# A change to a kernel

A Trainium2 kernel in raw Bass. Each change is traced through the code before it is run; then its result is given, and at the end why.

## The inputs

From the reference program:

~~~python
kernel_name = 'mk_conv_preact_d1_conv_nhwc256_90a124'
_drawn_inputs = setup_inputs
def setup_inputs(seed: int = 0):
    np.random.seed(seed)
    _w = jnp.asarray
    def _rec_inputs():
        import jax
        import jax.numpy as jnp
        _gk = jax.random.key(seed)
        x = -0.0003929 + 0.9999 * jax.random.normal(jax.random.fold_in(_gk, 1), (16, 64, 64, 256), jnp.float32)
        return x
    x = _rec_inputs()
    def _L0_conv_setup():
        import jax, jax.numpy as jnp
        import numpy as np
        B, H, W, C = (16, 64, 64, 256)
        key = jax.random.key(seed)
        k1, k2, k3 = jax.random.split(key, 3)
        x = jax.random.normal(k1, (B, H, W, C), dtype=jnp.float32)
        W_qkv = jax.random.normal(k2, (C, 3 * C), dtype=jnp.float32) / np.sqrt(C)
        W_out = jax.random.normal(k3, (C, C), dtype=jnp.float32) / np.sqrt(C)
        b_out = jnp.zeros((C,), dtype=jnp.float32)
        return {'x': x, 'W_qkv': W_qkv, 'W_out': W_out, 'b_out': b_out}
    _L0_conv_all = _L0_conv_setup()
    _L0_conv_in = {k: v for k, v in _L0_conv_all.items() if k in ('W_qkv', 'W_out', 'b_out', )}
    del _L0_conv_all
    return {
        "x": x,
        "L0_conv_W_qkv": _L0_conv_in["W_qkv"],
        "L0_conv_W_out": _L0_conv_in["W_out"],
        "L0_conv_b_out": _L0_conv_in["b_out"],
    }
def setup_inputs(seed=0):
    import zlib
    import numpy as np
    out = dict(_drawn_inputs(seed))
    spreads = {'L0_conv_b_out': (0.0, 0.1)}
    factors = {}
    for name, (base, spread) in spreads.items():
        noise = np.random.default_rng([zlib.crc32(name.encode()), seed]).standard_normal(out[name].shape)
        drawn = base * np.exp(spread * noise) if base else spread * noise
        out[name] = jnp.asarray(drawn.astype(out[name].dtype))
    for name, factor in factors.items():
        out[name] = (out[name] * factor).astype(out[name].dtype)
    return out
~~~

## The kernel

This version passes the check below. Parts that the changes do not touch are left out, as marked.

~~~python
from contextlib import ExitStack
import concourse.bass as bass
from concourse import mybir
ALU = mybir.AluOpType
ACT = mybir.ActivationFunctionType
AX_X = mybir.AxisListType.X
F32 = mybir.dt.float32
F32R = mybir.dt.float32r
P = 128
GROUPS = 32
EPS = 1e-5
TILES = 4
CH = TILES * P
NCH = 8
HALF = NCH // 2
DOUBLED = (0, 1, 2)
EMIT_ORDER = (3, 4, 5, 6, 7, 0, 1, 2)
X_SLOTS = 4
E_SLOTS = 3
S_SLOTS = 4
O_SLOTS = 2
XS_AFTER = {0: (4, 8), 2: (8, 12), 3: (12, 16)}
FIRST_XT = (8, 11, 15)
def build(nc: bass.Bass, xt: bass.AP, xn: bass.AP, w: bass.AP, b_out: bass.AP, out: bass.AP):
    B, _, _, CB, _ = xt.shape
    C = CB * P
    GC = C // GROUPS
    assert CB == 2 and xt.shape[1] == NCH and P % GC == 0 and B % 4 == 0 and B >= 8
    xt_chunks = xt.rearrange("b j p c n -> (b j) p (c n)")
    xt_halves = xt.rearrange("b j p c n -> (b j) p c n")
    xn_chunks = xn.rearrange("b j p t c -> (b j) p (t c)")
    out_chunks = out.rearrange("b j h p n -> (b j) p h n")
    with ExitStack() as ctx:
        def sb(name, shape, dt=F32):
            return ctx.enter_context(nc.sbuf_tensor(name, shape, dt))
        def psum(name, shape):
            return ctx.enter_context(nc.psum_tensor(name, shape, F32))
        def sem(name):
            return ctx.enter_context(nc.semaphore(name))
        XT = NCH + len(DOUBLED)
        xt_hi = sb("xt_hi", [P, XT, CB, CH], F32R)
        with nc.sbuf_tensor("xt_raw", [P, XT, CB, CH], F32) as xt_raw:
            pass
        xt_lo = sb("xt_lo", [P, XT, CB, CH], F32R)
        with nc.sbuf_tensor("e_raw", [P, NCH, TILES, C], F32) as e_raw:
            pass
        e_lo = sb("e_lo", [P, NCH, TILES, C], F32R)
        e_hi = sb("e_hi", [P, E_SLOTS, TILES, C], F32R)
        x_hi = sb("x_hi", [P, X_SLOTS, TILES, C + 2], F32R)
        with nc.sbuf_tensor("x_raw", [P, X_SLOTS, TILES, C], F32) as x_raw:
# ... lines 51 to 53 left out
        with nc.sbuf_tensor("w_setup", [P, 2, CB, C], F32) as w_setup:
# ... lines 55 to 59 left out
        with nc.sbuf_tensor("u_last", [P, CB, C], F32) as u_last:
            pass
        wk_lo = sb("wk_lo", [P, CB, C], F32R)
        with nc.sbuf_tensor("wq_t", [P, CB, C], F32) as wq_t:
# ... lines 64 to 75 left out
        grp = sb("grp", [P, P])
        mx = sb("mx", [P, C])
        with nc.sbuf_tensor("acc", [P, CB, C], F32) as acc:
# ... lines 79 to 83 left out
        with nc.sbuf_tensor("u_sb", [P, CB, C], F32) as u_sb:
# ... lines 85 to 89 left out
        mv = sb("mv", [P, CB, 2])
        dev = sb("dev", [P, CB])
        var2 = sb("var2", [P, CB])
        var_eps = sb("var_eps", [P, CB])
        neg_mean = sb("neg_mean", [P, 2, CB])
        rstd = sb("rstd", [P, 2, CB])
        m_blk = sb("m_blk", [P, 2, CB])
# ... lines 97 to 100 left out
        z0 = sb("z0", [P, CB])
        z = sb("z", [P, CB])
        rz = sb("rz", [P, CB])
        b_mean = sb("b_mean", [P, CB])
        bias = sb("bias", [P, CB])
        ps_k = psum("ps_k", [P, 2, 2, 2 * C])
        ps_g0 = psum("ps_g0", [P, CB, CH])
        ps_e = psum("ps_e", [P, CB, CH])
        ps_g = (ps_g0, ps_e)
        wk_loaded = sem("wk_loaded")
        wvo_loaded = sem("wvo_loaded")
        wq_loaded = sem("wq_loaded")
        b_loaded = sem("b_loaded")
        xt_loaded = [sem(f"xt_loaded{j}") for j in range(NCH)]
        x_loaded = [sem(f"x_loaded{s}") for s in range(X_SLOTS)]
        xs_loaded = [sem(f"xs_loaded{s}") for s in range(S_SLOTS)]
        stored = [sem(f"stored{s}") for s in range(O_SLOTS)]
        filled = sem("filled")
        consts_ready = sem("consts_ready")
# ... lines 120 to 122 left out
        mv_ready = sem("mv_ready")
        mean_ps = sem("mean_ps")
        mean_read = sem("mean_read")
        var2_ready = sem("var2_ready")
        var_ps = sem("var_ps")
        var_eps_ready = sem("var_eps_ready")
        rstd_ready = sem("rstd_ready")
        wk_hi_ready = sem("wk_hi_ready")
# ... lines 131 to 137 left out
        max_done = sem("max_done")
        t_ps = sem("t_ps")
        m_blk_ready = sem("m_blk_ready")
        bc_ps = sem("bc_ps")
        m_all_ready = sem("m_all_ready")
        dm_ready = sem("dm_ready")
        alpha_ready = sem("alpha_ready")
        sub_done = sem("sub_done")
        e_ready = sem("e_ready")
        e_hi_ready = sem("e_hi_ready")
        e_lo_ready = sem("e_lo_ready")
        g_ps = sem("g_ps")
        acc0_ready = sem("acc0_ready")
        z0_ready = sem("z0_ready")
        z_ready = sem("z_ready")
        rz_ready = sem("rz_ready")
        acc_hi_ready = sem("acc_hi_ready")
        acc_lo_ready = sem("acc_lo_ready")
        u_hi_ready = sem("u_hi_ready")
# ... lines 157 to 164 left out
        m_full_ready = sem("m_full_ready")
        m_lo_ready = sem("m_lo_ready")
        b_mean_ready = sem("b_mean_ready")
        bias_ps = sem("bias_ps")
        bias_ready = sem("bias_ready")
        e_ps = sem("e_ps")
        o_ready = sem("o_ready")
        def slot(j, parity):
            return NCH + DOUBLED.index(j) if parity and j in DOUBLED else j
        def images(engine, period):
            for b in range(B):
                period(b, b % 2, b < B - 1, b < B - 2)
        def combined(b):
            return (u_sb, m_hi, m_lo) if b < B - 1 else (u_last, wk_hi, wk_lo)
        def late(b, u, h):
            return b == B - 2 and CB * u + h >= CB * NCH - 3
        LATE = ((NCH - 2, 1), (NCH - 1, 0), (NCH - 1, 1))
        block = ctx.enter_context(nc.Block())
        @block.sync
        def _(sp):
            def row(ap, n):
                return ap[bass.ds(n, 1)].rearrange("a p n -> (a p) n")
            def load_xt(b, parity, j):
                sp.dma_start(xt_raw[:, slot(j, parity)].rearrange("p c n -> p (c n)"),
                             row(xt_chunks, b * NCH + j)).then_inc(xt_loaded[j], 16)
            def load_x(b, j):
                sp.dma_start(x_raw[:, j % X_SLOTS].rearrange("p t c -> p (t c)"),
                             row(xn_chunks, b * NCH + j)).then_inc(x_loaded[j % X_SLOTS], 16)
            def load_xs(b, q):
                src = xt_halves[bass.ds(b * NCH + q // CB, 1)][:, :, q % CB, :].rearrange("a p n -> (a p) n")
                sp.dma_start(xs[:, q % S_SLOTS, :], src).then_inc(xs_loaded[q % S_SLOTS], 16)
            def store(b, u):
                sp.wait_ge(o_ready, b * (CB * NCH) + CB * u + CB)
                sp.dma_start(out_chunks[bass.ds(b * NCH + EMIT_ORDER[u], 1)].rearrange("a p h n -> (a p) h n"),
                             o_stage[:, u % O_SLOTS]).then_inc(stored[u % O_SLOTS], 16)
# ... lines 200 to 202 left out
            for i, to in ((2, wv_t), (3, wo)):
                sp.dma_start(to, w[:, i]).then_inc(wvo_loaded, 16)
            for q in range(S_SLOTS):
                load_xs(1, q)
            sp.dma_start(wq_t[:], w[:, 1]).then_inc(wq_loaded, 16)
            sp.dma_start(b_col[:], b_out).then_inc(b_loaded, 16)
            for q in range(S_SLOTS, CB * NCH):
# ... lines 210 to 213 left out
                if q in FIRST_XT:
                    j = FIRST_XT.index(q)
                    sp.wait_ge(xt_hi_ready, j + 1)
                    load_xt(1, 1, j)
            def period(b, parity, more, more2):
                for j in range(X_SLOTS, NCH):
                    sp.wait_ge(g_ps, b * NCH + (j - X_SLOTS + 1))
                    load_x(b, j)
                if not more:
                    for u in range(LATE[0][0], NCH):
                        store(b - 1, u)
                if more2:
                    for q in range(S_SLOTS):
                        sp.wait_ge(bn_done, b * (NCH * CB) + 2 * NCH * CB - S_SLOTS + q + 1)
                        load_xs(b + 2, q)
                if more:
                    for j in range(X_SLOTS):
                        sp.wait_ge(g_ps, b * NCH + (j + NCH - X_SLOTS + 1))
                        load_x(b + 1, j)
                for u, j in enumerate(EMIT_ORDER):
                    if more2 or (more and j not in DOUBLED):
                        sp.wait_ge(e_ps, b * (CB * NCH) + CB * u + CB)
                        if j in DOUBLED:
                            load_xt(b + 2, parity, j)
                        else:
                            load_xt(b + 1, 1 - parity, j)
                    if not late(b, u, CB - 1):
                        store(b, u)
                    if more2 and u in XS_AFTER:
                        for q in range(*XS_AFTER[u]):
                            sp.wait_ge(bn_done, b * (NCH * CB) + 2 * NCH * CB + q - S_SLOTS + 1)
                            load_xs(b + 2, q)
# ... lines 246 to 249 left out
        def _(pool):
            nc.gpsimd.memset(one_col[:], 1.0).then_inc(consts_ready, 1)
            nc.gpsimd.memset(neg_half[:], -0.5).then_inc(consts_ready, 1)
            nc.gpsimd.memset(x_hi[:].bitcast(F32)[:, :, :, C:C + 2], 1.0).then_inc(consts_ready, 1)
            nc.gpsimd.memset(zero_eye[:], 0.0).then_inc(filled, 1)
            pool.wait_ge(filled, 1)
            nc.gpsimd.affine_select(out=ident, in_=ident, compare_op=ALU.not_equal, fill=1.0, base=0,
                                    pattern=[[-1, P]], channel_multiplier=1).then_inc(consts_ready, 1)
            nc.gpsimd.memset(grp[:], 1.0 / GC).then_inc(filled, 1)
            pool.wait_ge(filled, 2)
            g3 = grp[:].rearrange("p (g i) -> p g i", i=GC)
            nc.gpsimd.affine_select(out=g3, in_=g3, compare_op=ALU.is_ge, fill=0.0, base=0,
                                    pattern=[[-GC, P // GC], [0, GC]], channel_multiplier=1).then_inc(filled, 1)
            pool.wait_ge(filled, 3)
            nc.gpsimd.affine_select(out=g3, in_=g3, compare_op=ALU.is_ge, fill=0.0, base=GC - 1,
                                    pattern=[[GC, P // GC], [0, GC]], channel_multiplier=-1).then_inc(consts_ready, 1)
            def xt_low(b, parity, j, first=False):
                pool.wait_ge(xt_hi_ready, b * NCH + (j + 1))
                if first:
                    pool.wait_ge(bn_done, CB * (j + 1))
                s = slot(j, parity)
                nc.gpsimd.tensor_tensor(xt_lo[:, s], xt_raw[:, s], xt_hi[:, s].bitcast(F32),
                                        ALU.subtract).then_inc(xt_lo_ready, 1)
            def x_low(b, j):
                pool.wait_ge(x_hi_ready, b * NCH + (j + 1))
                s = j % X_SLOTS
                nc.gpsimd.tensor_tensor(x_lo[:, s], x_raw[:, s], x_hi[:, s, :, 0:C].bitcast(F32),
                                        ALU.subtract).then_inc(x_lo_ready, 1)
            def rstd_of(b, parity):
                pool.wait_ge(var_eps_ready, b + 1)
                nc.gpsimd.tensor_tensor(rstd[:, parity], var_eps[:], neg_half[:], ALU.pow).then_inc(rstd_ready, 1)
            for j in range(5):
                xt_low(0, 0, j, first=True)
            rstd_of(0, 0)
            pool.wait_ge(wk_ready, 1)
            for j in range(5, NCH):
                xt_low(0, 0, j, first=True)
            for j in range(X_SLOTS):
                x_low(0, j)
            pool.wait_ge(setup_sb, 3)
            nc.gpsimd.tensor_tensor(wq_lo[:], wq_t[:], wq_hi[:].bitcast(F32), ALU.subtract).then_inc(wq_lo_ready, 1)
            def period(b, parity, more, more2):
                n, np_ = b + 1, 1 - parity
                if more:
                    xt_low(n, np_, 0)
                    rstd_of(n, np_)
                for j in range(HALF, NCH):
                    x_low(b, j)
                if more:
                    pool.wait_ge(wk_ready, n + 1)
                    xt_low(n, np_, 1)
                    pool.wait_ge(u_lo_ready, b * CB + CB)
                    xt_low(n, np_, 2)
                    for j in range(X_SLOTS):
                        x_low(n, j)
                    for j in range(3, NCH):
                        xt_low(n, np_, j)
            images(pool, period)
        @block.tensor
        def _(pe):
            def k_mm(parity, j, t, ws, xs_, c, start, stop):
                return nc.tensor.matmul(ps_k[:, j % 2, t // 2, (t % 2) * C:(t % 2 + 1) * C],
                                        (xt_hi, xt_lo)[xs_][:, slot(j, parity), c, t * P:(t + 1) * P],
                                        (wk_hi, wk_lo)[ws][:, c, :],
                                        start=start, stop=stop, skip_group_check=True)
            def keys_high(b, parity, j, t0, t1):
                if t0 == 0:
                    pe.wait_ge(xt_hi_ready, b * NCH + (j + 1))
                    if j == 0:
                        pe.wait_ge(wk_ready, b + 1)
                    if j >= 2:
                        pe.wait_ge(max_done, b * (TILES * NCH) + TILES * (j - 1))
                for t in range(t0, t1):
                    for ws in (0, 1):
                        for c in range(CB):
                            k_mm(parity, j, t, ws, 0, c, t % 2 == 0 and ws == 0 and c == 0, False)
            def first_keys_high():
                pe.wait_ge(xt_hi_ready, 1)
                for ws in (0, 1):
                    for t in range(TILES):
                        for c in range(CB):
                            if t == 0:
                                pe.wait_ge((wk_hi_ready, wk_ready)[ws], 1)
                            k_mm(0, 0, t, ws, 0, c, t % 2 == 0 and ws == 0 and c == 0, False)
            def keys_low(b, parity, j, t0, t1):
                pe.wait_ge(xt_lo_ready, b * NCH + (j + 1))
                for t in range(t0, t1):
                    for c in range(CB):
                        last = k_mm(parity, j, t, 0, 1, c, False, c == CB - 1)
                    if t % 2 == 1:
                        last.then_inc(k_ps, 1)
            def keys(b, parity, j):
                keys_high(b, parity, j, 0, TILES)
                keys_low(b, parity, j, 0, TILES)
            def keys_tiles(b, parity, j, t0, t1):
                for t in range(t0, t1):
                    keys_high(b, parity, j, t, t + 1)
                    keys_low(b, parity, j, t, t + 1)
            def turn_max(b, blk):
                to = (ps_g0, ps_k[:, 0])[blk]
                pe.wait_ge(max_done, b * (TILES * NCH) + TILES * HALF * (blk + 1))
                for d in range(CB):
                    last = nc.tensor.transpose(to[:, 0, d * P:(d + 1) * P], mx[:, d * P:(d + 1) * P], ident)
                last.then_inc(t_ps, 1)
            def spread_max(b, blk):
                to = (ps_g0, ps_k[:, 0])[blk]
                pe.wait_ge(m_blk_ready, b * 2 + (blk + 1))
                for d in range(CB):
                    last = nc.tensor.matmul(to[:, 1, d * P:(d + 1) * P],
                                            m_blk[:, blk, d:d + 1].broadcast_to([P, P]), ident,
                                            start=(d == 0), stop=True, skip_group_check=True)
                last.then_inc(bc_ps, 1)
            def stats_mean(b):
                pe.wait_ge(mv_ready, b + 1)
                nc.tensor.matmul(ps_k[:, 1, 0, 0:CB], grp[:], mv[:, :, 0], start=True, stop=True).then_inc(mean_ps, 1)
            def stats_var(b):
                pe.wait_ge(var2_ready, b + 1)
                nc.tensor.matmul(ps_k[:, 1, 1, 0:CB], grp[:], var2[:], start=True, stop=True).then_inc(var_ps, 1)
            def gather_high(b, j):
                pe.wait_ge(e_hi_ready, b * NCH + (j + 1))
                if j == 0:
                    pe.wait_ge(sub_done, b * NCH + HALF)
                if j == HALF and not (isinstance(b, int) and b == 0):
                    pe.wait_ge(o_ready, b * (CB * NCH) - (len(LATE) if b == B - 1 else 0))
                pe.wait_ge(x_lo_ready, b * NCH + (j + 1))
                for t in range(TILES):
                    for d in range(CB):
                        w_ = e_hi[:, j % E_SLOTS, t, d * P:(d + 1) * P]
                        nc.tensor.matmul(ps_g[j // HALF][:, d, 0:C + 2], w_, x_hi[:, j % X_SLOTS, t, :],
                                         start=(j % HALF == 0 and t == 0), stop=False, skip_group_check=True)
                        nc.tensor.matmul(ps_g[j // HALF][:, d, 0:C], w_, x_lo[:, j % X_SLOTS, t, :],
                                         start=False, stop=False, skip_group_check=True)
            def gather_low(b, j):
                pe.wait_ge(e_lo_ready, b * NCH + (j + 1))
                for t in range(TILES):
                    for d in range(CB):
                        last = nc.tensor.matmul(ps_g[j // HALF][:, d, 0:C + 2], e_lo[:, j, t, d * P:(d + 1) * P],
                                                x_hi[:, j % X_SLOTS, t, :], start=False,
                                                stop=(j % HALF == HALF - 1 and t == TILES - 1),
                                                skip_group_check=True)
                last.then_inc(g_ps, 1)
            def gather(b, j):
                gather_high(b, j)
                gather_low(b, j)
            def combine_u(b):
                _, hi, _ = combined(b)
                for c in range(CB):
                    for d in range(CB):
                        if c == 0:
                            pe.wait_ge(acc_hi_ready, b * CB + (d + 1))
                            if b == 0 and d == 0:
                                pe.wait_ge(wq_lo_ready, 1)
                        for w_ in (wq_hi, wq_lo):
# ... lines 403 to 427 left out
            def bias_sum(b, parity):
                pe.wait_ge(m_full_ready, b + 1)
                for h in range(CB):
                    for c in range(CB):
                        last = nc.tensor.matmul(ps_g0[:, 0, h:h + 1], m_full[:, c, h * P:(h + 1) * P],
                                                neg_mean[:, parity, c:c + 1], start=(h == 0 and c == 0),
                                                stop=(c == CB - 1), skip_group_check=True)
                last.then_inc(bias_ps, 1)
            def out_psum(b, u, h):
                if late(b, u, h):
                    return (ps_k[:, 1, 0, :], ps_k[:, 1, 1, :], ps_k[:, 0, 0, :])[LATE.index((u, h))]
                return ps_e[:, h, :]
# ... lines 440 to 453 left out
            def emit_low(b, parity, u, h):
                if u == 0 and h == 0:
                    pe.wait_ge(m_lo_ready, b + 1)
                _, _, lo = combined(b)
                s = slot(EMIT_ORDER[u], parity)
                for c in range(CB):
                    last = nc.tensor.matmul(out_psum(b, u, h), lo[:, c, h * P:(h + 1) * P], xt_hi[:, s, c, :],
                                            start=False, stop=(c == CB - 1), skip_group_check=True)
                last.then_inc(e_ps, 1)
            def emit(b, parity, u):
                for h in range(CB):
                    if not late(b, u, h):
                        emit_high(b, parity, u, h)
                        emit_low(b, parity, u, h)
            def emit_late(b, parity, i):
                emit_high(b, parity, *LATE[i])
                emit_low(b, parity, *LATE[i])
# ... lines 471 to 480 left out
            keys_low(0, 0, 0, 0, TILES)
            for j in range(1, HALF):
                keys(0, 0, j)
            pe.wait_ge(wq_loaded, 16)
            for d in range(CB):
                last = nc.tensor.matmul(ps_e[:, 0, 0:C], one_col[:].broadcast_to([P, P]), wq_t[:, d, :],
                                        start=(d == 0), stop=(d == CB - 1))
            last.then_inc(setup_ps, 1)
            pe.wait_ge(wvo_lo_ready, 1)
            turn_max(0, 0)
            keys(0, 0, 4)
            spread_max(0, 0)
            for j in range(5, NCH):
                keys(0, 0, j)
            def period(b, parity, more, more2):
                n, np_ = b + 1, 1 - parity
                gather_high(b, 0)
                turn_max(b, 1)
                if more:
                    stats_mean(n)
                gather_low(b, 0)
                gather_high(b, 1)
                spread_max(b, 1)
                if more:
                    stats_var(n)
                gather_low(b, 1)
                for j in range(2, NCH):
                    gather(b, j)
                if more:
                    keys_tiles(n, np_, 0, 0, 4)
                else:
                    emit_late(b - 1, np_, 0)
                combine_u(b)
                if more:
                    keys_tiles(n, np_, 1, 0, 2)
                else:
                    emit_late(b - 1, np_, 1)
                combine_m(b)
                if more:
                    keys_tiles(n, np_, 1, 2, 4)
                else:
                    emit_late(b - 1, np_, 2)
                emit_high(b, parity, 0, 0)
                bias_sum(b, parity)
                emit_low(b, parity, 0, 0)
                emit_high(b, parity, 0, 1)
                emit_low(b, parity, 0, 1)
                if more:
                    keys(n, np_, 2)
                emit(b, parity, 1)
                for u in range(2, NCH):
                    emit(b, parity, u)
                    if more:
                        if u == 3:
                            turn_max(n, 0)
                        if u < NCH - 1:
                            keys(n, np_, u + 1)
                        if u == 3:
                            spread_max(n, 0)
            images(pe, period)
        @block.scalar
        def _(act):
            def xt_high(b, parity, j):
                act.wait_ge(xt_loaded[j], b * 16 + 16)
                s = slot(j, parity)
                nc.scalar.activation(xt_hi[:, s], xt_raw[:, s], ACT.Copy).then_inc(xt_hi_ready, 1)
            def x_high(b, j):
                act.wait_ge(x_loaded[j % X_SLOTS], b * 32 + 16 * (j // X_SLOTS) + 16)
                s = j % X_SLOTS
                nc.scalar.activation(x_hi[:, s, :, 0:C], x_raw[:, s], ACT.Copy).then_inc(x_hi_ready, 1)
            def keys_out(b, j, h):
                act.wait_ge(k_ps, b * (2 * NCH) + (2 * j + h + 1))
                nc.scalar.activation(e_raw[:, j, 2 * h:2 * h + 2, :].rearrange("p t c -> p (t c)"),
                                     ps_k[:, j % 2, h, :], ACT.Copy).then_inc(k_out, 1)
            def exps(b, j):
                act.wait_ge(sub_done, b * NCH + (j + 1))
                if j >= E_SLOTS:
                    act.wait_ge(g_ps, b * NCH + (j - E_SLOTS + 1))
                nc.scalar.activation(e_hi[:, j % E_SLOTS], e_raw[:, j], ACT.Exp).then_inc(e_hi_ready, 1)
                nc.scalar.activation(e_raw[:, j], e_raw[:, j], ACT.Exp).then_inc(e_ready, 1)
            def scales(b):
                act.wait_ge(dm_ready, b + 1)
                nc.scalar.activation(alpha[:], dm[:], ACT.Exp).then_inc(alpha_ready, 1)
            def wk_high(b, parity):
                act.wait_ge(rstd_ready, b + 1)
                for c in range(CB):
                    last = nc.scalar.activation(wk_hi[:, c, :], wk[:, c, :], ACT.Copy, scale=rstd[:, parity, c:c + 1])
                last.then_inc(wk_hi_ready, 1)
            def acc_high(b):
                act.wait_ge(rz_ready, b + 1)
                for d in range(CB):
                    act.wait_ge(acc_ready, b * CB + (d + 1))
                    nc.scalar.activation(combined(b)[1][:, d, :], acc[:, d, :], ACT.Copy,
                                         scale=rz[:, d:d + 1]).then_inc(acc_hi_ready, 1)
            def u_high(b, parity):
                for c in range(CB):
                    act.wait_ge(u_ready, b * CB + (c + 1))
                    nc.scalar.activation(u_hi[:, c, :], combined(b)[0][:, c, :], ACT.Copy,
                                         scale=rstd[:, parity, c:c + 1]).then_inc(u_hi_ready, 1)
            def emit_half(b, u, h):
                act.wait_ge(e_ps, b * (CB * NCH) + (CB * u + h + 1))
                if u == 0 and h == 0:
                    act.wait_ge(bias_ready, b + 1)
                if h == 0 and (b or u >= O_SLOTS):
                    act.wait_ge(stored[u % O_SLOTS], b * (16 * NCH // O_SLOTS) + 16 * (u // O_SLOTS))
                src = ps_e[:, h, :]
                if late(b, u, h):
                    src = (ps_k[:, 1, 0, :], ps_k[:, 1, 1, :], ps_k[:, 0, 0, :])[LATE.index((u, h))]
                nc.scalar.activation(o_stage[:, u % O_SLOTS, h, :], src, ACT.Identity,
                                     bias=bias[:, h:h + 1]).then_inc(o_ready, 1)
            def emit(b, u):
                for h in range(CB):
                    if not late(b, u, h):
                        emit_half(b, u, h)
            for j in range(NCH):
                xt_high(0, 0, j)
            act.wait_ge(wk_loaded, 16)
            wk_high(0, 0)
            act.wait_ge(consts_ready, 5)
            act.wait_ge(setup_ps, 1)
            nc.scalar.activation(wvo_hi[:], ps_g0[:, :, 0:C], ACT.Copy).then_inc(setup_sb, 1)
            for j in range(X_SLOTS):
                x_high(0, j)
                keys_out(0, j, 0)
                keys_out(0, j, 1)
            act.wait_ge(setup_ps, 2)
            nc.scalar.activation(wq_sum[:], ps_e[:, 0, 0:C], ACT.Copy).then_inc(setup_sb, 1)
            nc.scalar.activation(wq_hi[:], wq_t[:], ACT.Copy).then_inc(setup_sb, 1)
            for j in range(4, NCH):
                keys_out(0, j, 0)
                keys_out(0, j, 1)
                if j >= 5:
                    exps(0, j - 5)
            def period(b, parity, more, more2):
                n, np_ = b + 1, 1 - parity
                if more:
# ... lines 617 to 630 left out
                def both_out(j):
                    if more:
                        keys_out(n, j, 0)
                        keys_out(n, j, 1)
# ... lines 635 to 683 left out
        def _(dve):
            def bn_first(j):
                dve.wait_ge(xt_loaded[j], 16)
                for c in range(CB):
                    nc.vector.bn_stats(bn[:, c, j, :], xt_raw[:, j, c, :]).then_inc(bn_done, 1)
            def bn_half(b, q):
                dve.wait_ge(xs_loaded[q % S_SLOTS], b * (16 * NCH * CB // S_SLOTS) - 16 * NCH * CB // S_SLOTS
                            + 16 * (q // S_SLOTS) + 16)
                if q == 0:
                    dve.wait_ge(mv_ready, b)
                nc.vector.bn_stats(bn[:, q % CB, q // CB, :], xs[:, q % S_SLOTS, :]).then_inc(bn_done, 1)
            def bn_sum(b):
                dve.wait_ge(bn_done, b * (NCH * CB) + NCH * CB)
                nc.vector.memset(wait_holder[:], 0.0)
                for c in range(CB):
                    last = nc.vector.bn_aggr(mv[:, c, :], bn[:, c, :, :].rearrange("p k s -> p (k s)"))
                last.then_inc(mv_ready, 1)
            def mean_of(b, parity):
                dve.wait_ge(mean_ps, b + 1)
                nc.vector.tensor_tensor(dev[:], mv[:, :, 0], ps_k[:, 1, 0, 0:CB], ALU.subtract)
                nc.vector.tensor_scalar(neg_mean[:, parity, :], ps_k[:, 1, 0, 0:CB], -1.0, None,
                                        ALU.mult).then_inc(mean_read, 1)
                dve.wait_ge(mean_read, b + 1)
                for c in range(CB):
                    last = nc.vector.tensor_scalar(var2[:, c:c + 1], dev[:, c:c + 1], dev[:, c:c + 1], mv[:, c, 1:2],
                                                   ALU.mult, ALU.add)
                last.then_inc(var2_ready, 1)
            def var_of(b):
                dve.wait_ge(var_ps, b + 1)
                nc.vector.tensor_scalar(var_eps[:], ps_k[:, 1, 1, 0:CB], EPS, None, ALU.add).then_inc(var_eps_ready, 1)
            def wk_low(b, parity):
                dve.wait_ge(wk_hi_ready, b + 1)
                for c in range(CB):
                    last = nc.vector.scalar_tensor_tensor(out=wk_lo[:, c, :], in0=wk[:, c, :],
                                                          scalar=rstd[:, parity, c:c + 1],
                                                          in1=wk_hi[:, c, :].bitcast(F32),
                                                          op0=ALU.mult, op1=ALU.subtract)
                last.then_inc(wk_ready, 1)
            def key_max(b, j, h):
                dve.wait_ge(k_out, b * (2 * NCH) + (2 * j + h + 1))
                for t in (2 * h, 2 * h + 1):
                    tile = ps_k[:, j % 2, h, (t % 2) * C:(t % 2 + 1) * C]
                    if j % HALF == 0 and t == 0:
                        if j or b:
                            dve.wait_ge(t_ps, b * 2 + j // HALF)
                        nc.vector.tensor_copy(mx[:], tile).then_inc(max_done, 1)
                    else:
                        dve.wait_ge(max_done, b * (TILES * NCH) + (TILES * j + t))
                        nc.vector.tensor_tensor(mx[:], tile, mx[:], ALU.max).then_inc(max_done, 1)
            def key_maxes(b, j):
                key_max(b, j, 0)
                key_max(b, j, 1)
            def block_max(b, blk):
                src = (ps_g0, ps_k[:, 0])[blk]
                dve.wait_ge(t_ps, b * 2 + (blk + 1))
                nc.vector.tensor_reduce(m_blk[:, blk, :], src[:, 0, 0:C].rearrange("p (d n) -> p d n", d=CB),
                                        AX_X, ALU.max).then_inc(m_blk_ready, 1)
            def block_scales(b):
                dve.wait_ge(m_blk_ready, b * 2 + 2)
                nc.vector.tensor_reduce(m_all[:], m_blk[:].rearrange("p k d -> p d k"), AX_X,
                                        ALU.max).then_inc(m_all_ready, 1)
                dve.wait_ge(m_all_ready, b + 1)
                nc.vector.tensor_tensor(dm[:], m_blk[:], m_all[:].unsqueeze(1).broadcast_to([P, 2, CB]),
                                        ALU.subtract).then_inc(dm_ready, 1)
            def shift(b, j):
                blk = j // HALF
                src = (ps_g0, ps_k[:, 0])[blk]
                if j % HALF == 0:
                    dve.wait_ge(bc_ps, b * 2 + (blk + 1))
                nc.vector.tensor_tensor(e_raw[:, j], e_raw[:, j],
                                        src[:, 1, 0:C].unsqueeze(1).broadcast_to([P, TILES, C]),
                                        ALU.subtract).then_inc(sub_done, 1)
            def e_low(b, j):
                dve.wait_ge(e_ready, b * NCH + (j + 1))
                nc.vector.tensor_tensor(e_lo[:, j], e_raw[:, j], e_hi[:, j % E_SLOTS].bitcast(F32),
                                        ALU.subtract).then_inc(e_lo_ready, 1)
            def take_first(b):
                dve.wait_ge(g_ps, b * NCH + HALF)
                dve.wait_ge(alpha_ready, b + 1)
                nc.vector.tensor_tensor(z0[:], ps_g0[:, :, C], alpha[:, 0, :], ALU.mult).then_inc(z0_ready, 1)
                for d in range(CB):
                    last = nc.vector.tensor_scalar(acc[:, d, :], ps_g0[:, d, 0:C], alpha[:, 0, d:d + 1], None, ALU.mult)
                last.then_inc(acc0_ready, 1)
            def take_second(b):
                dve.wait_ge(g_ps, b * NCH + NCH)
                dve.wait_ge(z0_ready, b + 1)
                for d in range(CB):
                    last = nc.vector.scalar_tensor_tensor(out=z[:, d:d + 1], in0=ps_e[:, d, C:C + 1],
                                                          scalar=alpha[:, 1, d:d + 1], in1=z0[:, d:d + 1],
                                                          op0=ALU.mult, op1=ALU.add)
                last.then_inc(z_ready, 1)
                dve.wait_ge(z_ready, b + 1)
                nc.vector.reciprocal(rz[:], z[:]).then_inc(rz_ready, 1)
                dve.wait_ge(acc0_ready, b + 1)
                for d in range(CB):
                    nc.vector.scalar_tensor_tensor(out=acc[:, d, :], in0=ps_e[:, d, 0:C], scalar=alpha[:, 1, d:d + 1],
                                                   in1=acc[:, d, :], op0=ALU.mult, op1=ALU.add).then_inc(acc_ready, 1)
            def acc_low(b):
                for d in range(CB):
                    dve.wait_ge(acc_hi_ready, b * CB + (d + 1))
                    nc.vector.scalar_tensor_tensor(out=acc_lo[:, d, :], in0=acc[:, d, :], scalar=rz[:, d:d + 1],
                                                   in1=combined(b)[1][:, d, :].bitcast(F32), op0=ALU.mult,
                                                   op1=ALU.subtract).then_inc(acc_lo_ready, 1)
            def mean_bias(b, parity):
                if b == 0:
                    dve.wait_ge(b_loaded, 16)
                nc.vector.tensor_tensor(b_mean[:], b_col[:], neg_mean[:, parity, :],
                                        ALU.subtract).then_inc(b_mean_ready, 1)
            def take_u(b, parity):
                for c in range(CB):
                    dve.wait_ge(u_ps, b * CB + (c + 1))
                    nc.vector.scalar_tensor_tensor(out=combined(b)[0][:, c, :], in0=wq_sum[:],
                                                   scalar=neg_mean[:, parity, c:c + 1], in1=ps_g0[:, c, 0:C],
                                                   op0=ALU.mult, op1=ALU.add).then_inc(u_ready, 1)
            def u_low(b, parity):
                for c in range(CB):
                    dve.wait_ge(u_hi_ready, b * CB + (c + 1))
                    nc.vector.scalar_tensor_tensor(out=combined(b)[2][:, c, :], in0=combined(b)[0][:, c, :],
                                                   scalar=rstd[:, parity, c:c + 1],
                                                   in1=u_hi[:, c, :].bitcast(F32), op0=ALU.mult,
                                                   op1=ALU.subtract).then_inc(u_lo_ready, 1)
            def take_m(b, parity):
                for i in range(CB):
# ... lines 807 to 818 left out
                nc.vector.tensor_tensor(combined(b)[2][:], m_full[:], combined(b)[1][:].bitcast(F32),
                                        ALU.subtract).then_inc(m_lo_ready, 1)
            def bias_of(b):
                dve.wait_ge(bias_ps, b + 1)
                dve.wait_ge(b_mean_ready, b + 1)
                if not (isinstance(b, int) and b == 0):
                    dve.wait_ge(o_ready, b * (CB * NCH))
                nc.vector.tensor_tensor(bias[:], ps_g0[:, 0, 0:CB], b_mean[:], ALU.add).then_inc(bias_ready, 1)
            for j in range(NCH):
                bn_first(j)
            bn_sum(0)
            mean_of(0, 0)
            var_of(0)
            dve.wait_ge(rstd_ready, 1)
            bn_half(1, 0)
            wk_low(0, 0)
            for q in range(1, 4):
                bn_half(1, q)
            dve.wait_ge(setup_sb, 1)
            nc.vector.tensor_tensor(wvo_lo[:], ps_g0[:, :, 0:C], wvo_hi[:].bitcast(F32),
                                    ALU.subtract).then_inc(wvo_lo_ready, 1)
            for j in range(HALF):
                key_maxes(0, j)
                for q in range(4 + 2 * j, 6 + 2 * j if j < HALF - 1 else 11):
                    bn_half(1, q)
            block_max(0, 0)
            for q in range(11, 14):
                bn_half(1, q)
            key_maxes(0, 4)
            bn_half(1, 14)
            shift(0, 0)
            key_maxes(0, 5)
            shift(0, 1)
            bn_half(1, 15)
            shift(0, 2)
            key_maxes(0, 6)
            e_low(0, 0)
            shift(0, 3)
            bn_sum(1)
            key_maxes(0, 7)
            e_low(0, 1)
            def period(b, parity, more, more2):
                n, np_ = b + 1, 1 - parity
                def bn_halves(q0, q1):
                    if more2:
                        for q in range(q0, q1):
                            bn_half(b + 2, q)
                block_max(b, 1)
                if more:
                    mean_of(n, np_)
                block_scales(b)
                mean_bias(b, parity)
                shift(b, 4)
                if more:
                    var_of(n)
                if b == 0:
                    e_low(0, 2)
                e_low(b, 3)
                shift(b, 5)
                e_low(b, 4)
                take_first(b)
                shift(b, 6)
                e_low(b, 5)
                shift(b, 7)
                e_low(b, 6)
                e_low(b, 7)
                if more:
                    wk_low(n, np_)
                take_second(b)
                acc_low(b)
                if more:
                    key_max(n, 0, 0)
                take_u(b, parity)
                if more:
                    key_max(n, 0, 1)
                u_low(b, parity)
                take_m(b, parity)
                bias_of(b)
                if not more:
                    return
                key_maxes(n, 1)
                bn_halves(0, 4)
                key_maxes(n, 2)
                bn_halves(4, 8)
                key_maxes(n, 3)
                block_max(n, 0)
# ... lines 905 to 921 left out
def kernel(**inputs):
# ... lines 923 to 926 left out
    B, H, W, C = x.shape
    CB = C // P
# ... lines 929 to 936 left out
    for name, a in (("xt", xt), ("xn", xn), ("w", w), ("b_out", b_out)):
        arrays[f"in_{name}_dram"] = a
        args.append(nc.dram_tensor(f"in_{name}_dram", a.shape, mybir.dt.from_np(a.dtype), kind="ExternalInput").ap())
    o = nc.dram_tensor("out_0_dram", (B, NCH, CB, P, CH), F32, kind="ExternalOutput").ap()
# ... lines 941 to 945 left out
~~~

## The check

Each version is built for the chip and then run in the instruction-level simulator with its race detector on. The run must end, and the outputs must be finite and agree with the reference within bounds. A version can fail by a data race, a semaphore race, a deadlock, NaN or inf, wrong values, a read of memory that it has not written, or a refusal by the build. The simulator fills memory that was never written with NaN and refuses most reads of bytes that still belong to an earlier tile. The race detector takes semaphore waits and drains, with what follows from them, as order. Queue order serves between TensorE's matmuls and transposes, except in the row-tile case below; on another engine it does not order a compute instruction's write after an earlier compute instruction's read, whatever the distance. It also counts as data races, when nothing orders them, two engines on one PSUM bank and 32-partition quadrant, reads included; two matmuls from different row tiles of one tiling mode into one bank and quadrant; and two Pool instructions in which different Q7 cores both read or both write the same 16 partitions, the cores being counted from each operand's start partition. A wait on an engine's compute instruction covers its earlier compute instructions. Most reads of SBUF or PSUM bytes last written under another tensor's name are refused, padding included.

## Change 1, to the kernel above

~~~diff
--- before.py
+++ after.py
@@ -21,6 +21,7 @@
 O_SLOTS = 2
 XS_AFTER = {0: (4, 8), 2: (8, 12), 3: (12, 16)}
 FIRST_XT = (8, 11, 15)
+POOL_LOW = 3
 def build(nc: bass.Bass, xt: bass.AP, xn: bass.AP, w: bass.AP, b_out: bass.AP, out: bass.AP):
     B, _, _, CB, _ = xt.shape
     C = CB * P
@@ -107,6 +108,8 @@
         ps_g0 = psum("ps_g0", [P, CB, CH])
         ps_e = psum("ps_e", [P, CB, CH])
         ps_g = (ps_g0, ps_e)
+        ps_mean, ps_var = ps_k[:, 0, 0, C:C + CB], ps_k[:, 0, 0, C + CB:C + 2 * CB]
+        ps_exp = ps_k[:, 1].rearrange("p h n -> p (h n)")
         wk_loaded = sem("wk_loaded")
         wvo_loaded = sem("wvo_loaded")
         wq_loaded = sem("wq_loaded")
@@ -144,6 +147,7 @@
         alpha_ready = sem("alpha_ready")
         sub_done = sem("sub_done")
         e_ready = sem("e_ready")
+        e_lo_first = sem("e_lo_first")
         e_hi_ready = sem("e_hi_ready")
         e_lo_ready = sem("e_lo_ready")
         g_ps = sem("g_ps")
@@ -174,6 +178,8 @@
         def images(engine, period):
             for b in range(B):
                 period(b, b % 2, b < B - 1, b < B - 2)
+        def e_lo_count(b, j):
+            return b * NCH + j + 1 - POOL_LOW
         def combined(b):
             return (u_sb, m_hi, m_lo) if b < B - 1 else (u_last, wk_hi, wk_lo)
         def late(b, u, h):
@@ -275,6 +281,10 @@
                 s = j % X_SLOTS
                 nc.gpsimd.tensor_tensor(x_lo[:, s], x_raw[:, s], x_hi[:, s, :, 0:C].bitcast(F32),
                                         ALU.subtract).then_inc(x_lo_ready, 1)
+            def first_e_low(j):
+                pool.wait_ge(e_ready, j + 1)
+                nc.gpsimd.tensor_tensor(e_lo[:, j], e_raw[:, j], e_hi[:, j % E_SLOTS].bitcast(F32),
+                                        ALU.subtract).then_inc(e_lo_first, 1)
             def rstd_of(b, parity):
                 pool.wait_ge(var_eps_ready, b + 1)
                 nc.gpsimd.tensor_tensor(rstd[:, parity], var_eps[:], neg_half[:], ALU.pow).then_inc(rstd_ready, 1)
@@ -288,18 +298,24 @@
                 x_low(0, j)
             pool.wait_ge(setup_sb, 3)
             nc.gpsimd.tensor_tensor(wq_lo[:], wq_t[:], wq_hi[:].bitcast(F32), ALU.subtract).then_inc(wq_lo_ready, 1)
+            for j in range(POOL_LOW):
+                first_e_low(j)
             def period(b, parity, more, more2):
                 n, np_ = b + 1, 1 - parity
                 if more:
                     xt_low(n, np_, 0)
-                    rstd_of(n, np_)
+                    if b:
+                        rstd_of(n, np_)
                 for j in range(HALF, NCH):
                     x_low(b, j)
+                    if b == 0 and j == NCH - 2:
+                        rstd_of(n, np_)
                 if more:
                     pool.wait_ge(wk_ready, n + 1)
                     xt_low(n, np_, 1)
                     pool.wait_ge(u_lo_ready, b * CB + CB)
                     xt_low(n, np_, 2)
+                    pool.wait_ge(m_lo_ready, b + 1)
                     for j in range(X_SLOTS):
                         x_low(n, j)
                     for j in range(3, NCH):
@@ -361,10 +377,10 @@
                 last.then_inc(bc_ps, 1)
             def stats_mean(b):
                 pe.wait_ge(mv_ready, b + 1)
-                nc.tensor.matmul(ps_k[:, 1, 0, 0:CB], grp[:], mv[:, :, 0], start=True, stop=True).then_inc(mean_ps, 1)
+                nc.tensor.matmul(ps_mean, grp[:], mv[:, :, 0], start=True, stop=True).then_inc(mean_ps, 1)
             def stats_var(b):
                 pe.wait_ge(var2_ready, b + 1)
-                nc.tensor.matmul(ps_k[:, 1, 1, 0:CB], grp[:], var2[:], start=True, stop=True).then_inc(var_ps, 1)
+                nc.tensor.matmul(ps_var, grp[:], var2[:], start=True, stop=True).then_inc(var_ps, 1)
             def gather_high(b, j):
                 pe.wait_ge(e_hi_ready, b * NCH + (j + 1))
                 if j == 0:
@@ -380,7 +396,10 @@
                         nc.tensor.matmul(ps_g[j // HALF][:, d, 0:C], w_, x_lo[:, j % X_SLOTS, t, :],
                                          start=False, stop=False, skip_group_check=True)
             def gather_low(b, j):
-                pe.wait_ge(e_lo_ready, b * NCH + (j + 1))
+                if b == 0 and j < POOL_LOW:
+                    pe.wait_ge(e_lo_first, j + 1)
+                else:
+                    pe.wait_ge(e_lo_ready, e_lo_count(b, j))
                 for t in range(TILES):
                     for d in range(CB):
                         last = nc.tensor.matmul(ps_g[j // HALF][:, d, 0:C + 2], e_lo[:, j, t, d * P:(d + 1) * P],
@@ -496,16 +515,20 @@
                 n, np_ = b + 1, 1 - parity
                 gather_high(b, 0)
                 turn_max(b, 1)
-                if more:
+                if more and b:
                     stats_mean(n)
                 gather_low(b, 0)
                 gather_high(b, 1)
                 spread_max(b, 1)
-                if more:
+                if more and b:
                     stats_var(n)
                 gather_low(b, 1)
                 for j in range(2, NCH):
                     gather(b, j)
+                    if b == 0 and j == 3:
+                        stats_mean(n)
+                    if b == 0 and j == 4:
+                        stats_var(n)
                 if more:
                     keys_tiles(n, np_, 0, 0, 4)
                 else:
@@ -557,7 +580,10 @@
                 if j >= E_SLOTS:
                     act.wait_ge(g_ps, b * NCH + (j - E_SLOTS + 1))
                 nc.scalar.activation(e_hi[:, j % E_SLOTS], e_raw[:, j], ACT.Exp).then_inc(e_hi_ready, 1)
-                nc.scalar.activation(e_raw[:, j], e_raw[:, j], ACT.Exp).then_inc(e_ready, 1)
+                if j > HALF:
+                    act.wait_ge(e_lo_ready, e_lo_count(b, j - 1))
+                to = ps_exp if j >= HALF else e_raw[:, j].rearrange("p t c -> p (t c)")
+                nc.scalar.activation(to, e_raw[:, j].rearrange("p t c -> p (t c)"), ACT.Exp).then_inc(e_ready, 1)
             def scales(b):
                 act.wait_ge(dm_ready, b + 1)
                 nc.scalar.activation(alpha[:], dm[:], ACT.Exp).then_inc(alpha_ready, 1)
@@ -700,8 +726,8 @@
                 last.then_inc(mv_ready, 1)
             def mean_of(b, parity):
                 dve.wait_ge(mean_ps, b + 1)
-                nc.vector.tensor_tensor(dev[:], mv[:, :, 0], ps_k[:, 1, 0, 0:CB], ALU.subtract)
-                nc.vector.tensor_scalar(neg_mean[:, parity, :], ps_k[:, 1, 0, 0:CB], -1.0, None,
+                nc.vector.tensor_tensor(dev[:], mv[:, :, 0], ps_mean, ALU.subtract)
+                nc.vector.tensor_scalar(neg_mean[:, parity, :], ps_mean, -1.0, None,
                                         ALU.mult).then_inc(mean_read, 1)
                 dve.wait_ge(mean_read, b + 1)
                 for c in range(CB):
@@ -710,7 +736,7 @@
                 last.then_inc(var2_ready, 1)
             def var_of(b):
                 dve.wait_ge(var_ps, b + 1)
-                nc.vector.tensor_scalar(var_eps[:], ps_k[:, 1, 1, 0:CB], EPS, None, ALU.add).then_inc(var_eps_ready, 1)
+                nc.vector.tensor_scalar(var_eps[:], ps_var, EPS, None, ALU.add).then_inc(var_eps_ready, 1)
             def wk_low(b, parity):
                 dve.wait_ge(wk_hi_ready, b + 1)
                 for c in range(CB):
@@ -755,7 +781,9 @@
                                         ALU.subtract).then_inc(sub_done, 1)
             def e_low(b, j):
                 dve.wait_ge(e_ready, b * NCH + (j + 1))
-                nc.vector.tensor_tensor(e_lo[:, j], e_raw[:, j], e_hi[:, j % E_SLOTS].bitcast(F32),
+                exact = ps_exp if j >= HALF else e_raw[:, j].rearrange("p t c -> p (t c)")
+                nc.vector.tensor_tensor(e_lo[:, j].rearrange("p t c -> p (t c)"), exact,
+                                        e_hi[:, j % E_SLOTS].bitcast(F32).rearrange("p t c -> p (t c)"),
                                         ALU.subtract).then_inc(e_lo_ready, 1)
             def take_first(b):
                 dve.wait_ge(g_ps, b * NCH + HALF)
@@ -839,30 +867,42 @@
                                     ALU.subtract).then_inc(wvo_lo_ready, 1)
             for j in range(HALF):
                 key_maxes(0, j)
-                for q in range(4 + 2 * j, 6 + 2 * j if j < HALF - 1 else 11):
+                for q in ((4, 5), (6, 7), (8,), ())[j]:
                     bn_half(1, q)
             block_max(0, 0)
-            for q in range(11, 14):
+            for q in range(9, 12):
                 bn_half(1, q)
             key_maxes(0, 4)
-            bn_half(1, 14)
             shift(0, 0)
             key_maxes(0, 5)
             shift(0, 1)
-            bn_half(1, 15)
             shift(0, 2)
             key_maxes(0, 6)
-            e_low(0, 0)
             shift(0, 3)
-            bn_sum(1)
             key_maxes(0, 7)
-            e_low(0, 1)
-            def period(b, parity, more, more2):
+            def first_gather():
+                block_max(0, 1)
+                block_scales(0)
+                mean_bias(0, 0)
+                bn_half(1, 12)
+                bn_half(1, 13)
+                shift(0, 4)
+                e_low(0, 3)
+                bn_half(1, 14)
+                bn_half(1, 15)
+                bn_sum(1)
+                shift(0, 5)
+                e_low(0, 4)
+                mean_of(1, 1)
+                take_first(0)
+                shift(0, 6)
+                var_of(1)
+                e_low(0, 5)
+                shift(0, 7)
+                e_low(0, 6)
+                e_low(0, 7)
+            def gather_steps(b, parity, more):
                 n, np_ = b + 1, 1 - parity
-                def bn_halves(q0, q1):
-                    if more2:
-                        for q in range(q0, q1):
-                            bn_half(b + 2, q)
                 block_max(b, 1)
                 if more:
                     mean_of(n, np_)
@@ -871,8 +911,6 @@
                 shift(b, 4)
                 if more:
                     var_of(n)
-                if b == 0:
-                    e_low(0, 2)
                 e_low(b, 3)
                 shift(b, 5)
                 e_low(b, 4)
@@ -882,6 +920,16 @@
                 shift(b, 7)
                 e_low(b, 6)
                 e_low(b, 7)
+            def period(b, parity, more, more2):
+                n, np_ = b + 1, 1 - parity
+                def bn_halves(q0, q1):
+                    if more2:
+                        for q in range(q0, q1):
+                            bn_half(b + 2, q)
+                if b == 0:
+                    first_gather()
+                else:
+                    gather_steps(b, parity, more)
                 if more:
                     wk_low(n, np_)
                 take_second(b)
~~~

### Trace

1. Hunks in order.
- `POOL_LOW = 3`: a constant.
- `ps_mean`, `ps_var`: views of `ps_k[:, 0, 0]`, columns 256-257 and 258-259. `ps_exp`: `ps_k[:, 1]` flattened, 1024 fp32.
- New semaphore `e_lo_first`; `e_lo_count(b, j)` = 8b + j - 2.
- Pool: `first_e_low` for j = 0..2 reads `e_raw`, `e_hi` and writes `e_lo`. `rstd_of(1)` moves behind `x_low(0, 6)`. A wait on `m_lo_ready` is added.
- PE: stats matmuls go to `ps_mean`, `ps_var`. `gather_low` takes the new semaphore and counts. For b == 0 the stats follow gathers 3 and 4; for b >= 1 they stay put.
- ACT: the second Exp for j >= 4 writes `ps_exp`, with a wait on `e_lo_ready` for j > 4.
- DVE: `mean_of`, `var_of` read the new places. `e_low` reads `ps_exp` for j >= 4. The head is reordered; `first_gather` and `gather_steps` are split.

2. PSUM geometry. `ps_k` is `[P, 2, 2, 512]` fp32, so each `[j % 2, h]` is 2 KiB, one bank. `ps_k` takes four banks, `ps_g0` two and `ps_e` two: eight in all. `ps_mean` and `ps_var` both sit in bank (0,0); `ps_exp` fills banks (1,0) and (1,1).

3. Does the Exp into `ps_exp` at b = 0, j = 4 meet a reader of the old keys? ACT waits `sub_done` >= 5, from `shift(0, 4)`. That stands on DVE behind `key_maxes(0, 7)`, the last reader of `ps_k[:, 1]`, whose matmuls had finished by then. ACT's own `keys_out(0, 7, ...)` had read the same banks, and `key_max` waits `k_out` 16 for it, so the order flows back through `sub_done`. ScalarE may write fp32 to PSUM. `act.wait_ge(sub_done, ...)` closes it.

4. Is `ps_exp` overwritten too soon? At j = 5, `act.wait_ge(e_lo_ready, e_lo_count(0, 4))` asks for 2. DVE raises 1 at `e_low(0, 3)` and 2 at `e_low(0, 4)`. At j = 7 it asks for 4, met by `e_low(0, 6)`. At b = 1, j = 5 it asks for 10: five from image 0, then `e_low(1, 0..4)` reach 10. Afterwards `keys_tiles(n, np_, 1, 0, 2)` and `keys_tiles(n, np_, 1, 2, 4)` write banks (1,x), on PE behind `gather_low(b, 7)`, which waited for `e_low(b, 7)`. Closed. `e_low` has one PSUM input and one SBUF input, which VectorE may take.

5. Pool's share: `first_e_low(0)` waits `e_ready` >= 1 and touches SBUF only. `gather_low(0, 0)` waits `e_lo_first` >= 1; at j = 2 it waits for 3; at j = 3 it turns to `e_lo_ready` >= 1. `e_hi` slot 0 is reused at j = 3 after `g_ps` >= 1, which follows `gather_low(0, 0)` and thus Pool's read. All operands start at partition 0, so each Q7 core keeps its own partitions. No fault here.

6. Does period 0 stall? PE issues `stats_mean(1)` after `gather(0, 3)`, which needs `e_low(0, 3)`; that precedes `bn_sum(1)` on DVE. `mean_of(1, 1)` follows `e_low(0, 4)`, whose Exp needs no mean. `stats_var(1)` follows `gather(0, 4)`; `var_of(1)` precedes `e_low(0, 5)`, and gather 4 does not need that. Pool reaches `rstd_of(1)` behind `x_low(0, 4..6)`; ACT's matching `x_high` calls are in lines left out. On the printed lines there is no cycle.

7. Stats in period 0: does the matmul into bank (0,0) meet DVE's `block_max(0, 1)`? `turn_max(b, 1)` writes `to = ps_k[:, 0]`, `to[:, 0, ...]`, bank (0,0), and `block_max(0, 1)` reads it. PE then runs `spread_max(0, 1)`, which waits `m_blk_ready` >= 2, raised by that read. `stats_mean(1)` comes later on PE, so it is ordered. `shift(0, 4..7)` reads `src[:, 1, 0:C]`, bank (0,1), a different one. Clear for b = 0.

8. Stats in period 1, where the order is the old one. PE issues:
`gather_high(1, 0)`, `turn_max(1, 1)`, `if more and b: stats_mean(2)`, `gather_low(1, 0)`, `gather_high(1, 1)`, `spread_max(1, 1)`.
`turn_max(1, 1)` transposes into bank (0,0), columns 0..255, and its last transpose raises `t_ps` to 4. DVE's `gather_steps(1)` begins with `block_max(1, 1)`: it waits `t_ps` >= 4 and reduces `src[:, 0, 0:C]`, bank (0,0), all 128 partitions, then raises `m_blk_ready` to 4.
`stats_mean(2)` writes `ps_mean`, bank (0,0), all 128 partitions. Does anything hold it behind the DVE read?

9. The only wait in `stats_mean(2)` is `pe.wait_ge(mv_ready, 3)`. `mv_ready` comes from `bn_sum(2)` on DVE. In `gather_steps(1)`, `block_max(1, 1)` is followed at once by `mean_of(2, 0)`, which waits `mean_ps` >= 2 + 1, raised by `stats_mean(2)`. No `bn_sum` lies between them, so `bn_sum(2)` must be before `block_max(1, 1)` on DVE: it belongs to period 0's tail (left out), or else the kernel would stall. A wait on it therefore says nothing about the later read. PE's first wait on `m_blk_ready` 4 is in `spread_max(1, 1)`, after `stats_mean(2)`.

10. Could an earlier wait help? `gather_high(1, 0)` waits `e_hi_ready`, `sub_done` >= 12, `x_lo_ready`; `turn_max(1, 1)` waits `max_done` >= 64. All precede `turn_max`, while `block_max(1, 1)` can start only after it. So no wait on PE orders the matmul after the reduce. In the other direction, `block_max` waits only for the transposes, not for the matmul that follows. The two are unordered, on one bank and the same four quadrants, and in time they fall together: both become free as the last transpose ends.

11. Distinct columns do not help. The Trainium skill's PSUM page states that a TensorE write and a VectorE read in one bank and quadrant collide even at disjoint columns. The old place, `ps_k[:, 1, 0, 0:CB]`, was in a bank that `block_max` did not read. The finding holds for b = 1 and recurs for each later b with `more`.

12. Remaining: `stats_var(n)` for b >= 1 comes after `spread_max`, hence after `block_max`, and its `var2_ready` wait follows DVE's reads of `ps_mean`. That one is ordered. `emit_late` in the last image uses `ps_k` after `gather_low(b, 7)`, hence after the last `ps_exp` read. Parts of `combine_u`, `combine_m`, `take_m` and `emit_high` are left out and play no role in the finding.

13. Weighing: the counts and period 0 hold, and no stall, unwritten read or illegal operand appears on the printed lines. The one fault is the unordered pair `stats_mean(2)` on PE against `block_max(1, 1)` on DVE in bank (0,0), present on every schedule. The forecast is a data race by PSUM bank conflict, first met in the second image.

Verdict before the run: it fails with a data race (chance of passing: 4 in 100).

### Result

The version failed with a data race.

~~~text
PsumBankConflict: PSUM bank conflict (core 0): DVE READ(ps_k) and the earlier PE WRITE(ps_k) both use PSUM bank 0, partitions 0-31, and nothing orders them: the earlier instruction is PE instruction #741 and engine DVE is only synchronized with PE instructions through #740.
Prior Instruction I-2779 :  PE Matmult wait:S[mv_ready]>=3 out=[dt.float32@ps_k_set+256:[[2048, 128], [1, 2]]] in=[dt.float32@mv_set:[[4, 128], [2, 2]], dt.float32@grp_set:[[128, 128], [1, 128]]] start_tensor_calc=True stop_tensor_calc=True tile_size=(128, 128) tile_position=(0, 0)  update:S[mean_ps]++1
Current Instruction I-14381 : DVE TensorReduce wait:S[t_ps]>=4 out=[dt.float32@m_blk_set+2:[[4, 128], [1, 2]]] in=[dt.float32@ps_k_set:[[2048, 128], [128, 2], [1, 128]]] op=AluOpType.max axis=AxisListType.X  update:S[m_blk_ready]++1
~~~

## Trying a fix

Steps 8 to 11 found this. The earlier write, I-2779 with `mv_ready` >= 3, is `stats_mean(2)` on `ps_mean`; the current read, I-14381 with `t_ps` >= 4, is `block_max(1, 1)`. PE needs `m_blk_ready` >= 4 before the write; period 0 and `stats_var` already follow that read.

~~~diff
--- before.py
+++ after.py
@@ -517,4 +517,5 @@
                 turn_max(b, 1)
                 if more and b:
+                    pe.wait_ge(m_blk_ready, b * 2 + 2)
                     stats_mean(n)
                 gather_low(b, 0)
~~~

`block_max(b, 1)` raises `m_blk_ready` to 2b + 2, so the matmul now follows its read of bank (0,0). No cycle arises: `block_max` waits only on `t_ps` from the preceding transposes, and `mean_of` stands behind it on DVE. `spread_max` already uses the same count, and the next increment needs a later `turn_max`. The remaining risk is a second fault in later images, behind the first or in left-out lines. Chance of passing: 88 in 100.

The patched version passed the check.

The run confirms that ordering `stats_mean` after `block_max` for b >= 1 removes the conflict and causes no deadlock; the patched version was not run on a chip. This cures the fault and keeps every part of the change. It gives up the overlap of the reduce with the matmul and with what follows it on PE, `gather_low(b, 0)` and `gather_high(b, 1)`. The printed lines offer another order that was not run: `stats_mean(n)` could stand behind `spread_max(b, 1)`, whose wait on `m_blk_ready` already has the needed count.

## Why change 1 failed

The deciding rule is in the check and on the PSUM page: two engines on one bank and quadrant need an order, whatever the columns.

Before the change the order of issue was the same, and only the separate bank of `ps_k[:, 1, 0, 0:CB]` protected it.

A chip would be harmed when the accesses overlap: the Trainium skill's PSUM page gives `PSUM_COLLISION`, wrong data in the reader and status 1004. The overlap is not run.

The trace in hindsight. The forecast was right. Steps 8 to 10 decided it by listing PE's waits and finding the one on `m_blk_ready` only after `stats_mean(2)`.

Step 9 places `bn_sum(2)` in left-out lines, by the argument that the kernel would otherwise stall. Step 10's "in time they fall together" is a guess about timing; the message shows only missing order. Step 11's recurrence for later images follows from the same lines, but the failing run stopped at the second image. Step 6 leans on unseen `x_high` calls; the patched version keeps that order, and its pass settles in the simulator the doubt about a stall there.

To carry over. When a small PSUM result is moved to free columns of another bank, list every access to that bank and its quadrants in every period, and check that waits, directly or through one another, order each new write and read against the accesses of other engines. Where one period is reordered and the others keep the old order, trace both.
